# Seven-pass graph network: edge gathers, one-hot window sums, node updates

A Trainium2 kernel in raw Bass, and a series of changes to it. Each change is traced through the code, then its result is given.

In each fast pass Pool gathers table rows for five 128-edge tiles at a time into nine slots of `BIG`, and every gather adds 16 to `gathered[s]`. DVE builds one-hot matrices in `OH` and in the spline passes scales the rows in place; PE multiplies rows by one-hots into the PSUM window `WIN` and adds to `chunk_done`; ACT copies each finished window to `STG`. `chunk_done` starts with nine credits and holds Pool back from a slot until PE has summed its previous chunk. On Pool the last unit of an odd `z.units` runs with a constant index, and gathers of padding tiles at or past `z.filled`, at most four by the assertion and all in slot 8, are skipped; `rows_landed` subtracts them from the waits. Node updates trail the edge units by `z.lag`.

## The inputs

The reference program's inputs, by name, type and shape:

~~~text
x: float32 [12500, 64]
src: int32 [212500]
dst: int32 [212500]
edge_attr_16: float32 [212500, 16]
edge_attr_2: float32 [212500, 2]
edge_attr_32: float32 [212500, 32]
L0_gnn_weights: float32 [2, 25, 64, 64]
L0_gnn_roots: float32 [2, 64, 64]
L0_gnn_biases: float32 [2, 64]
L0_gnn_final_w: float32 [64, 192]
L0_gnn_final_b: float32 [64]
L2_gnn_mW1: float32 [160, 128]
L2_gnn_mb1: float32 [128]
L2_gnn_mW2: float32 [128, 64]
L2_gnn_mb2: float32 [64]
L2_gnn_uW1: float32 [128, 128]
L2_gnn_ub1: float32 [128]
L2_gnn_uW2: float32 [128, 64]
L2_gnn_ub2: float32 [64]
L3_gnn_W0: float32 [64, 144]
L3_gnn_b0: float32 [64]
L3_gnn_W1: float32 [64, 144]
L3_gnn_b1: float32 [64]
L3_gnn_W2: float32 [64, 144]
L3_gnn_b2: float32 [64]
L3_gnn_g0: float32 [64]
L3_gnn_be0: float32 [64]
L3_gnn_g1: float32 [64]
L3_gnn_be1: float32 [64]
~~~

## The kernel

This version passes the check below. Parts that the changes do not touch are left out, as marked.

~~~python
import concourse.bass as bass
from concourse import mybir
from contextlib import ExitStack
P = 128
F = 64
CT = 5
CHUNKS = 3
TILES = CT * CHUNKS
UNIT = 3
SLOTS = UNIT * CHUNKS
AHEAD = 2
PAIR = 2
RING = PAIR * UNIT
PARTS = 3
NB = 3
ROWS_STEP = NB * P
TAIL = 2
PAIRS = 20
PAIR_W = 2 * F
CELL_W = 2 * PAIR_W
CAT_E = 17
SUM0_W = CELL_W + CAT_E
FEAT_E = 32
HID = 128
QW = P - FEAT_E
EPS = 1e-5
F32 = mybir.dt.float32
I32 = mybir.dt.int32
ALU = mybir.AluOpType
ACT = mybir.ActivationFunctionType
AX = mybir.AxisListType
class Sizes:
    def __init__(self, nodes, edges):
        self.nodes = nodes
        self.groups = -(-edges // (TILES * P * UNIT)) * UNIT
        self.tiles = self.groups * TILES
        self.chunks = self.groups * CHUNKS
        self.units = self.groups // UNIT
        self.rows = -(-(nodes + 1 + P) // ROWS_STEP) * ROWS_STEP
        self.blocks = self.rows // P
        self.steps = self.blocks // NB
        self.lag = self.units - self.steps + TAIL
        self.zero_from = ROWS_STEP * (self.steps - TAIL)
        self.filled = -(-edges // P)
        assert self.tiles - self.filled < CT
class Links:
    def __init__(self, dve, done, step, per_step):
        self.dve, self.done, self.base, self.per_step, self.n = dve, done, step * per_step, per_step, 0
    def __call__(self, instruction):
        self.n += 1
        instruction.then_inc(self.done, 1)
        self.dve.wait_ge(self.done, self.base + self.n)
    def end(self):
        assert self.n == self.per_step, (self.n, self.per_step)
def gnn_program(nc, z, t):
    with ExitStack() as ctx:
        def sb(name, shape, dt=F32):
            return ctx.enter_context(nc.sbuf_tensor(name, shape, dt))
        def dram(name, shape, dt=F32):
            return nc.dram_tensor(name, shape, dt).ap()
# ... lines 61 to 63 left out
        def sem(name):
            if name not in named:
                named[name] = ctx.enter_context(nc.semaphore(name))
            return named[name]
        t_cell = [dram(f"t_cell{l}", (z.rows * PAIRS, PAIR_W)) for l in range(2)]
        t_gcn = dram("t_gcn", (z.rows, F))
# ... lines 70 to 81 left out
        X = sb("X", [P, z.blocks, F])
        H = sb("H", [P, z.blocks, F])
        REL = sb("REL", [P, z.tiles])
        S17 = sb("S17", [P, z.blocks, CAT_E])
        INVD = sb("INVD", [P, z.blocks])
        DINV = sb("DINV", [P, z.blocks])
        MASK = sb("MASK", [P, z.blocks])
        FLAG = sb("FLAG", [P, 1], I32)
        IOTA = sb("IOTA", [P, P])
        PIDX = sb("PIDX", [P, 1])
        TRASH = sb("TRASH", [P, 1])
        IDENT = sb("IDENT", [P, P])
        LOWER = sb("LOWER", [P, P])
        CARRY = sb("CARRY", [P, P])
        DELTA = sb("DELTA", [P, z.groups])
        ROW0 = sb("ROW0", [P, P])
        ONES = sb("ONES", [P, P])
        CELLS = sb("CELLS", [P, z.tiles + RING * TILES], I32)
        SRCS = sb("SRCS", [P, z.tiles + RING * TILES], I32)
        INT = sb("INT", [P, max(P, z.blocks)], I32)
        TINY = sb("TINY", [P, 8, NB])
        SMALL = sb("SMALL", [P, 4])
        STAT = sb("STAT", [P, 4, F])
        CHUNKB = sb("CHUNKB", [P, z.chunks])
        WBASE = sb("WBASE", [P, z.chunks], I32)
        QSLOT = sb("QSLOT", [P, z.chunks])
        WK = sb("WK", [2 * F, 25 * F])
        RFW = [sb(f"RFW{l}", [F + 1, 2 * F]) for l in range(2)]
# ... lines 110 to 117 left out
        WDS = sb("WDS", [2 * F, 3, F])
        WE = sb("WE", [CAT_E, 3, F])
        GAM = sb("GAM", [P, 2, F])
        BET = sb("BET", [P, 2, F])
        OH = sb("OH", [P, CHUNKS, CT * P])
        IDX = sb("IDX", [P, RING, TILES], I32)
        COEF = sb("COEF", [P, UNIT, TILES * 4])
        EA = sb("EA", [P, UNIT, TILES * CAT_E])
        STG = sb("STG", [P, SUM0_W])
        SIDX = sb("SIDX", [P, 1], I32)
        QIDX = sb("QIDX", [P, 1], I32)
        QG = sb("QG", [P, HID])
        ROWS = sb("ROWS", [P, P])
        AG = sb("AG", [P, NB * SUM0_W])
        ST = sb("ST", [P, NB, P])
        HT = sb("HT", [P, NB * P])
        XC = sb("XC", [P, NB, F])
        SQ = sb("SQ", [P, NB, F])
        RO = sb("RO", [P, NB, F])
        SE = sb("SE", [P, NB, CAT_E])
        TP = sb("TP", [P, NB, HID])
        TQ = sb("TQ", [P, NB, HID])
        UT = sb("UT", [HID, NB * P])
        T17 = UT
        SLOT_W = CT * SUM0_W
        XW_W = PAIRS * PAIR_W
        g_end = SLOTS * SLOT_W
        big_end = g_end + max(3 * XW_W, z.blocks * F + 2 * F)
        BIG = sb("BIG", [P, big_end])
        DSTF = BIG[:, SLOT_W:SLOT_W + z.tiles]
        SLOTF = BIG[:, SLOT_W + z.tiles:SLOT_W + 2 * z.tiles]
        SLOTI = BIG[:, SLOT_W + 2 * z.tiles:SLOT_W + 3 * z.tiles].bitcast(I32)
        COEFT = BIG[:, big_end - 4 * z.tiles:big_end]
        coeft = COEFT.rearrange("p (t s) -> p t s", s=4)
        XW = {"n0": [BIG[:, big_end - (3 - n) * XW_W:big_end - (2 - n) * XW_W] for n in range(3)],
              "n1": [BIG[:, big_end - (3 - n) * XW_W:big_end - (2 - n) * XW_W] for n in range(3)]}
        def slot(s, width, stride):
            tiles = BIG[:, s * SLOT_W:s * SLOT_W + CT * stride].rearrange("p (j w) -> p j w", w=stride)
            return tiles[:, :, 0:width]
        extra = [BIG[:, s * SLOT_W + CT * HID:s * SLOT_W + 2 * CT * HID] for s in range(SLOTS)]
        RR = [extra[c].bitcast(I32) for c in range(CHUNKS)]
        SZ = [extra[CHUNKS + c] for c in range(CHUNKS)]
        QM = [extra[2 * CHUNKS + c][:, 0:HID] for c in range(CHUNKS)]
        strides = [SUM0_W, SUM0_W, F, HID, F, F, F]
        def sums(width):
            return AG[:, 0:NB * width].rearrange("p (b c) -> p b c", c=width)
        PS = ctx.enter_context(nc.psum_tensor("PS", [P, 8 * 512], F32))
        def bank(b, cols, rows=P):
            return PS[0:rows, b * 512:b * 512 + cols]
        def blocks_of(ap, width):
            return ap.rearrange("p (b w) -> p b w", w=width)
        WIN, ROW = bank(0, SUM0_W), bank(6, P)
        PIOTA = bank(1, P)
        PCOEF = [PS[:, 512 + P + gi * TILES * 4:512 + P + (gi + 1) * TILES * 4] for gi in range(UNIT)]
        HIDP = bank(2, CT * HID)
        TB = {"n0": 2, "n1": 4, "n2": 2, "n3": 2, "n4": 5, "n5": 2, "n6": 2, "n7": 2}
        RF = bank(6, NB * 2 * F)
        FB = bank(4, NB * F)
        CELL0 = 3
        PQ0 = 3
        AGG = bank(6, NB * F)
        YB = bank(4, NB * F)
        UB = bank(7, NB * P)
        T17B = 3
        MB = bank(4, NB * F)
        MOMENTS = bank(7, 2 * F)
        FIRST = PS[:, 7 * 512 + 2 * F:7 * 512 + 3 * F]
# ... lines 185 to 188 left out
        def since(ph, what):
            return z.steps * sum(per_step[what][:int(ph[1:])])
        phase_done = sem("phase_done")
        flag_ready = sem("flag_ready")
# ... lines 193 to 195 left out
        ea_copied, coef_copied = sem("ea_copied"), sem("coef_copied")
        gathered = [sem(f"gathered{s}") for s in range(SLOTS)]
        list_ready, idx_in = sem("list_ready"), sem("idx_in")
        coef_in = [sem(f"coef_in{s}") for s in range(UNIT)]
# ... lines 200 to 208 left out
        CREDIT_CHUNKS = SLOTS
        CREDIT_STORE = 16
        block = ctx.enter_context(nc.Block())
        def per_route(eng, flag, fast, slow):
            with eng.If(flag):
                fast()
            with eng.Else():
                slow()
        def all_units(eng, body, node):
            with eng.Fori(0, z.lag) as u:
                for s in range(SLOTS):
                    body(u, s, False, False)
            for s in range(SLOTS):
                body(z.lag, s, False, False)
                node(s, 0)
            with eng.Fori(z.lag + 1, z.units - 1) as u:
                for s in range(SLOTS):
                    body(u, s, False, False)
                    node(s, u - z.lag)
            for s in range(SLOTS):
                body(z.units - 1, s, False, True)
                node(s, z.units - 1 - z.lag)
        def edged_units(eng, body, node):
            for s in range(SLOTS):
                body(0, s, True, False)
            with eng.Fori(1, z.lag) as u:
                for s in range(SLOTS):
                    body(u, s, False, False)
            with eng.Fori(z.lag, z.units - 1) as u:
                for s in range(SLOTS):
                    body(u, s, False, False)
                    node(s, u - z.lag)
            last = z.units - 1
            for s in range(SLOTS):
                body(last, s, False, True)
                node(s, last - z.lag)
        def units_of(lo, hi, eng, unit):
            if lo < hi and lo % PAIR:
                unit(lo, lo // PAIR, 1)
                lo += 1
            if lo + 1 < hi:
                with eng.Fori(lo // PAIR, hi // PAIR) as w:
                    for h in range(PAIR):
                        unit(w * PAIR + h, w, h)
            if hi > lo and hi % PAIR:
                unit(hi - 1, hi // PAIR, 0)
        def paired_units(eng, body, node):
            def early(u, w, h):
                for s in range(SLOTS):
                    body(u, s, w, h, False, PAIR)
            def late(u, w, h):
                for s in range(SLOTS):
                    body(u, s, w, h, False, PAIR)
                    node(s, u - z.lag)
            for s in range(SLOTS):
                body(0, s, 0, 0, True, PAIR)
            units_of(1, z.lag, eng, early)
            units_of(z.lag, z.units - PAIR, eng, late)
            for u in range(z.units - PAIR, z.units):
                for s in range(SLOTS):
                    body(u, s, u // PAIR, u % PAIR, False, z.units - 1 - u)
                    node(s, u - z.lag)
        def tail_steps(node):
            for k in range(z.steps - TAIL, z.steps):
                for s in range(SLOTS):
                    node(s, k)
        def every_step(eng, node):
            for s in range(SLOTS):
                node(s, 0)
            with eng.Fori(1, z.steps - 1) as k:
                for s in range(SLOTS):
                    node(s, k)
            for s in range(SLOTS):
                node(s, z.steps - 1)
        def is_step(k, at):
            return isinstance(k, int) and k == at
        def corner_pairs(v):
            row = bank(CELL0 + v, 5 * F)
            return bass.AP(row.tensor, row.offset, [row.ap[0], [F, 4], [1, 2 * F]])
        def cell_buffer(ph, b):
            return XW[ph][b % len(XW[ph])]
        def pairs_of(ph, b, v):
            return cell_buffer(ph, b).rearrange("p (u v c) -> p v u c", u=4, v=5)[:, v, :, :]
        def free_cells(eng, ph, k, b):
            n = len(XW[ph])
            mine = len(range(b % n, NB, n))
            eng.wait_ge(sem(f"{ph}_cells_stored{b % n}"), (k * mine + b // n + 1) * 16)
        def rows_landed(n, u, s):
            whole = CT * (z.units * n + u + 1)
            if s < SLOTS - 1:
                return 16 * whole
            ended = n + 1 if is_step(u, z.units - 1) else n
            return 16 * (whole - ended * (z.tiles - z.filled))
        def blocks_in(q):
            return slice(z.blocks * q // PARTS, z.blocks * (q + 1) // PARTS)
        def hold(eng):
            eng.sem_inc(turn_sem, 1)
        def load_flag(eng):
            eng.wait_ge(flag_ready, 1)
            return eng.value_load(FLAG[0:1, 0:1], min_val=0, max_val=1)
        @block.sync
        def _(sp):
            loaded, zeroed = sem("loaded"), sem("zeroed")
            todo = [(REL[:, :].bitcast(I32), t["dst"]), (SLOTI, t["src"]), (SRCS[:, 0:z.tiles], t["src"]),
                    (X[:, :, :].rearrange("p b f -> p (b f)")[:, 0:z.tiles * 2], t["ea2"]),
                    (WK[0:F, :], t["wk0"]), (WK[F:2 * F, :], t["wk0"]), (FW2[:, :], t["fw"][2 * F:3 * F, :]),
                    (MW1[0:F, 0:HID], t["mw1"][0:F, :]), (MW1[0:F, HID:2 * HID], t["mw1"][F:2 * F, :]),
                    (MW1[F:F + 1, HID:2 * HID], t["mb1"]),
# ... lines 317 to 341 left out
            def zero(acc, start):
                width = acc.shape[1]
                rows = acc[start:, :].rearrange("(b p) c -> p b c", p=P)
                none = AG[:, 0:width].unsqueeze(1).to_broadcast([P, (z.rows - start) // P, width])
                sp.dma_start(rows, none).then_inc(zeroed, 16)
# ... lines 347 to 371 left out
            def cells_stored(ph):
                n = len(XW[ph])
                for b in range(n):
                    sp.wait_ge(sem(f"{ph}_cells_stored{b}"), 16 + 16 * z.steps * len(range(b, NB, n)))
                    hold(sp)
# ... lines 377 to 384 left out
            def store_rows(ph, table, k, source, what, ready, credit=0):
                sp.wait_ge(ready, k + 1 + credit)
                hold(sp)
                sp.dma_start(table.rearrange("(b p) c -> p b c", p=P)[:, bass.ds(k * NB, NB), :],
                             source).then_inc(sem(f"{ph}_{what}_stored"), 16)
# ... lines 390 to 441 left out
                def body(u, s, first, last):
                    c, gi = s % CHUNKS, s // CHUNKS
                    g = u * UNIT + gi
                    if kind == "spline" and c == 0 and not (last and gi + AHEAD >= UNIT):
                        if not (first and gi == 0):
                            sp.wait_ge(coef_copied, gb + g)
                            hold(sp)
                            if n == 0:
                                sp.wait_ge(ea_copied, g)
                                hold(sp)
                        load_coefficients(g + AHEAD, (gi + AHEAD) % UNIT)
                def node(s, k):
                    node_slot(n, s, k, CREDIT_STORE + 16 * (gb + (k + z.lag) * UNIT - 1))
# ... lines 455 to 468 left out
            def slow_pass(n):
# ... lines 470 to 479 left out
                def body(i, first):
                    if not first:
                        sp.wait_ge(gathered[0], 16 * (tb + i))
                        hold(sp)
                    sp.dma_start(IDX[:, 0, 0:1], lists[:, bass.ds(i, 1)]).then_inc(idx_in, 16)
                    if not first:
                        sp.wait_ge(chunk_done, CREDIT_CHUNKS + tb + i)
                        hold(sp)
                    if kind == "spline":
                        sp.dma_start(COEF[:, 0, 0:4], coef_d[:, bass.ds(i * 4, 4)]).then_inc(coef_in[0], 16)
                    if n == 0:
                        sp.dma_start(EA[:, 0, 0:CAT_E], t["ea17"].rearrange("p t c -> p (t c)")
                                     [:, bass.ds(i * CAT_E, CAT_E)]).then_inc(ea_in[0], 16)
                    if kind == "mlp":
                        if not first:
                            sp.wait_ge(qg_in, 16 * i)
                            hold(sp)
                        sp.dma_start(QIDX[:, :], t["dst"][:, bass.ds(i, 1)]).then_inc(qidx_in, 16)
                        sp.dma_start(SZ[0][QW:P, 0:P], t["ef"][:, bass.ds(i * P, P)]).then_inc(ef_in[0], 16)
                if kind == "mlp":
                    sp.dma_start(QM[0][QW:P, :], t["mw1"][2 * F:2 * F + FEAT_E, :]).then_inc(sem("mwe_in"), 16)
                body(0, True)
                with sp.Fori(1, z.tiles) as i:
                    body(i, False)
                sp.wait_ge(scattered, 16 * z.tiles * (n + 1))
                hold(sp)
                every_step(sp, lambda s, k: node_slot(n, s, k, CREDIT_STORE))
            with sp.Fori(0, z.steps) as k:
                for b in range(NB):
                    store_cells("n0", k, b)
# ... lines 510 to 514 left out
        def _(pool):
# ... lines 516 to 522 left out
            nc.gpsimd.tensor_copy(MASK[:, :], INT[:, 0:z.blocks]).then_inc(sem("iota_ready"), 1)
            flag = load_flag(pool)
            def fast_pass(n):
                kind, table, width, acc = passes[n]
                cb, gb = z.chunks * n, z.groups * n
                def unit(u, w, h):
                    for s in range(SLOTS):
                        at = h * UNIT + s // CHUNKS
                        if s % CHUNKS == 0:
                            pool.wait_ge(list_ready, gb + u * UNIT + s // CHUNKS + 1)
                        pool.wait_ge(chunk_done, cb + u * SLOTS + s + 1)
                        hold(pool)
                        to = slot(s, width, strides[n])
                        for j in range(CT):
                            column = s % CHUNKS * CT + j
                            if isinstance(u, int) and (u * SLOTS + s) * CT + j >= z.filled:
                                continue
                            nc.gpsimd.indirect_dma_start(
                                to[:, j, :], None, table,
                                bass.IndirectOffsetOnAxis(ap=IDX[:, at, column:column + 1], axis=0)
                            ).then_inc(gathered[s], 16)
                units_of(0, z.units, pool, unit)
            def slow_pass(n):
                kind, table, width, acc = passes[n]
                tb = z.tiles * n
                def scatter(j):
                    pool.wait_ge(win_staged, tb + j + 2)
                    pool.wait_ge(slots_staged, tb + j + 1)
                    hold(pool)
                    nc.gpsimd.indirect_dma_start(acc, bass.IndirectOffsetOnAxis(ap=SIDX[:, 0:1], axis=0),
                                                 STG[:, 0:acc.shape[1]], None, compute_op=ALU.add
                                                 ).then_inc(scattered, 16)
                def body(i, first):
                    pool.wait_ge(idx_in, 16 * (tb + i + 1))
                    if not first:
                        pool.wait_ge(chunk_done, CREDIT_CHUNKS + tb + i)
                    hold(pool)
                    nc.gpsimd.indirect_dma_start(
                        slot(0, width, strides[n])[:, 0, :], None, table,
                        bass.IndirectOffsetOnAxis(ap=IDX[:, 0, 0:1], axis=0)).then_inc(gathered[0], 16)
                    if kind == "mlp":
                        pool.wait_ge(qidx_in, 16 * (i + 1))
                        hold(pool)
                        nc.gpsimd.indirect_dma_start(QG[:, :], None, t_q, bass.IndirectOffsetOnAxis(
                            ap=QIDX[:, 0:1], axis=0)).then_inc(qg_in, 16)
                    if not first:
                        scatter(i - 1)
                pool.wait_ge(acc_clear, 1)
                body(0, True)
                with pool.Fori(1, z.tiles) as i:
                    body(i, False)
                scatter(z.tiles - 1)
            for n in range(len(passes)):
# ... lines 576 to 578 left out
        def _(pe):
            pe.wait_ge(sem("dst_ready"), 1)
            nc.tensor.matmul(bank(7, z.chunks), ROW0[:, :], DSTF.rearrange("p (c j) -> p c j", j=CT)[:, :, 0],
                             start=True, stop=True).then_inc(sem("base_ps"), 1)
            pe.wait_ge(sem("misfits_ready"), 1)
            nc.tensor.matmul(bank(7, 1), ONES[:, :], SMALL[:, 0:1], start=True, stop=True
                             ).then_inc(sem("misfits_ps"), 1)
            pe.sem_inc(chunk_done, CREDIT_CHUNKS)
            flag = load_flag(pe)
            def turn(ph, k, r, rounds, src, cols, to=None, waits=True):
                if waits:
                    pe.wait_ge(sem(f"stage{r}"), since(ph, f"stage{r}") + k + 1)
                hold(pe)
                b0 = (TB[ph] if to is None else to) * 512
                for b in range(NB):
                    last = nc.tensor.transpose(PS[0:cols, b0 + b * P:b0 + (b + 1) * P], src[:, b, 0:cols], IDENT[:, :])
                last.then_inc(sem("turned"), 1)
            def turned_back(ph, k, r, rounds):
                pe.wait_ge(sem("copied"), since(ph, "copied") + rounds * k + r + 1)
            def cells(ph, k, b):
                for v in range(5):
                    if v % 2:
                        pe.wait_ge(sem(f"{ph}_xw_dve"), 2 * (k * NB + b) + v // 2 + 1)
                    else:
                        pe.wait_ge(sem(f"{ph}_xw_act"), 3 * (k * NB + b) + v // 2 + 1)
                    half = (5 * b + v) % 2
# ... lines 605 to 614 left out
            def node_slot(n, s, k):
# ... lines 616 to 640 left out
                if n == 3:
                    if s == 1:
                        pe.wait_ge(sem("sums_in"), since(ph, "sums_in") + 16 * (k + 1))
                        turn(ph, k, 0, 2, sums(HID), P, waits=False)
                    if s == 2:
                        turned_back(ph, k, 0, 2)
# ... lines 647 to 649 left out
                    if s == 5:
                        turned_back(ph, k, 1, 2)
                        nc.tensor.matmul(UB, UW1[:, :], HT[:, :], start=True, stop=True
                                         ).then_inc(sem("n4_u_ps"), 1)
                    if s == 6:
                        pe.wait_ge(sem("n4_u_ready"), k + 1)
                        products(sem("n4_y_ps"), [UT[:, :]], [UW2[:, :]], F, lambda b: 4 * 512 + b * F)
                if n >= 4:
# ... lines 658 to 661 left out
                    if s == 3:
                        turned_back(ph, k, 1, 2)
                        products(sem(f"{ph}_m_ps"), [HT[:, :], T17[0:CAT_E, :]], [WDS[:, l, :], WE[:, l, :]], F,
                                 lambda b: 4 * 512 + b * F)
                    if l < 2 and s == 5 and is_step(k, 0):
                        pe.wait_ge(sem(f"{ph}_h_ready"), 1)
                        for b in range(NB):
                            done = nc.tensor.matmul(FIRST, ONES[:, :], H[:, b, :], start=(b == 0), stop=(b == NB - 1))
                        done.then_inc(sem(f"{ph}_first_ps"), 1)
                    if l < 2 and s == 7:
                        pe.wait_ge(sem(f"{ph}_off_ready"), k + 1)
                        for b in range(NB):
                            done = nc.tensor.matmul(MOMENTS, ONES[:, :], TP[:, b, :],
                                                    start=(is_step(k, 0) and b == 0),
                                                    stop=(is_step(k, z.steps - 1) and b == NB - 1))
                        done.then_inc(sem(f"{ph}_moments"), 1)
            def fast_pass(n):
                kind, table, width, acc = passes[n]
                out_w = acc.shape[1]
                cb, gb, ub = z.chunks * n, z.groups * n, z.units * n
                def carry(g):
                    pe.wait_ge(win_staged, gb + g + 1)
                    pe.wait_ge(carry_ready, gb + g + 1)
                    nc.tensor.matmul(WIN[:, 0:out_w], CARRY[:, :], STG[:, 0:out_w], start=True, stop=False)
                def sum_chunk(s):
                    src = slot(s, out_w, strides[n])
                    for j in range(CT):
                        last = nc.tensor.matmul(WIN[:, 0:out_w], OH[:, s % CHUNKS, j * P:(j + 1) * P], src[:, j, :],
                                                start=False, stop=(s % CHUNKS == CHUNKS - 1 and j == CT - 1))
                    last.then_inc(chunk_done, 1)
                def body(u, s, first, last):
                    c, g = s % CHUNKS, u * UNIT + s // CHUNKS
                    pe.wait_ge(oh_ready, cb + u * SLOTS + s + 1)
                    if kind == "spline":
                        pe.wait_ge(prod_ready, cb + u * SLOTS + s + 1)
                    else:
                        pe.wait_ge(gathered[s], rows_landed(n, u, s))
                    if n == 0 and c == 0:
                        pe.wait_ge(ea_copied, g + 1)
                    if c == 0:
                        carry(g)
                    sum_chunk(s)
                def sum_hidden(u, s):
                    pe.wait_ge(hid_ready, u * SLOTS + s + 1)
                    pe.wait_ge(oh_ready, cb + u * SLOTS + s + 1)
                    if s % CHUNKS == 0:
                        carry(u * UNIT + s // CHUNKS)
                    sum_chunk(s)
                def mlp_body(u, s, first, last):
                    at, c = u * SLOTS + s, s % CHUNKS
                    pe.wait_ge(oht_ready, at + 1)
                    pe.wait_ge(ef_in[c], 16 * (u * UNIT + s // CHUNKS + 1))
                    pe.wait_ge(q_in[c], 16 * (u * UNIT + s // CHUNKS + 1))
                    if not (first and s == 0):
                        pe.wait_ge(hid_added, at)
                    for j in range(CT):
                        done = nc.tensor.matmul(HIDP[:, j * HID:(j + 1) * HID], SZ[c][:, j * P:(j + 1) * P], QM[c],
                                                start=True, stop=True)
                    done.then_inc(hid_done, 1)
                    if s > 0:
# ... lines 722 to 724 left out
                def node(s, k):
                    node_slot(n, s, k)
                if kind == "mlp":
                    pe.wait_ge(sem("mwe_in"), 16 * CHUNKS)
                    edged_units(pe, mlp_body, node)
                    sum_hidden(z.units - 1, SLOTS - 1)
                else:
                    all_units(pe, body, node)
                tail_steps(node)
            def slow_pass(n):
# ... lines 735 to 737 left out
                if n == 0:
                    with pe.Fori(0, z.tiles) as i:
                        pe.wait_ge(sem("tile_staged"), i + 1)
                        nc.tensor.matmul(ROW, ROWS[:, :], IDENT[:, :], start=True, stop=True
                                         ).then_inc(sem("tile_row"), 1)
                if kind == "mlp":
                    pe.wait_ge(sem("mwe_in"), 16)
                    pe.wait_ge(sem("sz_zeroed"), 1)
                def body(i, first):
                    pe.wait_ge(row_staged, tb + i + 1)
                    nc.tensor.matmul(ROW, ROWS[:, :], IDENT[:, :], start=True, stop=True).then_inc(row_ready, 1)
                    if kind == "mlp":
                        pe.wait_ge(ef_in[0], 16 * (i + 1))
                        if not first:
                            pe.wait_ge(hid_added, i)
                        nc.tensor.matmul(HIDP[:, 0:HID], SZ[0][:, 0:P], QM[0], start=True, stop=True
                                         ).then_inc(hid_done, 1)
                        pe.wait_ge(hid_ready, i + 1)
                    pe.wait_ge(oh_ready, tb + i + 1)
                    if kind == "spline":
                        pe.wait_ge(prod_ready, tb + i + 1)
                    else:
                        pe.wait_ge(gathered[0], 16 * (tb + i + 1))
                    if n == 0:
                        pe.wait_ge(ea_copied, i + 1)
                    pe.wait_ge(win_staged, tb + i + 1)
                    nc.tensor.matmul(WIN[:, 0:out_w], OH[:, 0, 0:P], slot(0, out_w, strides[n])[:, 0, :],
                                     start=True, stop=True).then_inc(chunk_done, 1)
                body(0, True)
                with pe.Fori(1, z.tiles) as i:
# ... lines 768 to 783 left out
        def _(act):
# ... lines 785 to 789 left out
            def turned(ph, k, r, rounds, rows, to=HT, b=None):
                act.wait_ge(sem("turned"), since(ph, "turned") + rounds * k + r + 1)
                nc.scalar.activation(to[0:rows, :], bank(TB[ph] if b is None else b, NB * P, rows), copy
                                     ).then_inc(sem("copied"), 1)
            def root(ph, k):
                act.wait_ge(sem("var"), since(ph, "var") + k + 1)
                nc.scalar.activation(TINY[:, 3, :], TINY[:, 2, :], ACT.Sqrt).then_inc(sem("rstd"), 1)
            def cells(ph, k, b):
                free_cells(act, ph, k, b)
                for v in range(0, 5, 2):
                    act.wait_ge(sem(f"{ph}_xw_ps"), k * 5 * NB + 5 * b + v + 1)
                    nc.scalar.activation(pairs_of(ph, b, v), corner_pairs(v), copy).then_inc(sem(f"{ph}_xw_act"), 1)
# ... lines 802 to 846 left out
            def fast_pass(n):
# ... lines 848 to 857 left out
                def stage_window(g):
                    act.wait_ge(chunk_done, CREDIT_CHUNKS + CHUNKS * (gb + g + 1))
                    act.wait_ge(sums_landed, 16 * (gb + g) + CREDIT_STORE)
                    nc.scalar.activation(STG[:, 0:out_w], WIN[:, 0:out_w], copy).then_inc(win_staged, 1)
# ... lines 862 to 866 left out
                def copy_list(g, to):
                    nc.scalar.activation(IDX[:, to, :], lists[:, bass.ds(g * TILES, TILES)], copy
                                         ).then_inc(list_ready, 1)
                def next_list(g, h, gi, left):
                    if left >= PAIR:
                        copy_list(g + RING, h * UNIT + gi)
                def load_mlp(c, to):
                    act.dma_start(RR[to][0:QW, :], t["dst_row"][0:1, bass.ds(c * CT * P, CT * P)]
                                 .to_broadcast([QW, CT * P])).then_inc(rr_in[to], 16)
                    act.dma_start(SZ[to][QW:P, :], t["ef"][:, bass.ds(c * CT * P, CT * P)]).then_inc(ef_in[to], 16)
                    at = act.value_load(WBASE[0:1, bass.ds(c, 1)], min_val=0, max_val=z.nodes)
                    act.dma_start(QM[to][0:QW, :], t_q[bass.ds(at, QW), :]).then_inc(q_in[to], 16)
                def relu(u, s):
                    act.wait_ge(hid_added, u * SLOTS + s + 1)
                    nc.scalar.activation(slot(s, HID, HID), slot(s, HID, HID), ACT.Relu).then_inc(hid_ready, 1)
                def body(u, s, w, h, first, left):
                    c, gi = s % CHUNKS, s // CHUNKS
                    g = u * UNIT + gi
                    if n == 0 and c == 0 and not (left == 0 and gi == UNIT - 1):
                        to = (gi + 1) % UNIT
                        copy_attributes(g + 1, to, u if to > 0 else u + 1)
                    if c == CHUNKS - 1:
                        stage_window(g)
                        next_list(g, h, gi, left)
                        store_window(g)
# ... lines 892 to 911 left out
                def node(s, k):
                    node_slot(n, s, k)
# ... lines 914 to 933 left out
                def body(i, first):
                    if n == 0:
                        act.wait_ge(ea_in[0], 16 * (i + 1))
                        if not first:
                            act.wait_ge(chunk_done, CREDIT_CHUNKS + i)
                        nc.scalar.activation(slot(0, SUM0_W, SUM0_W)[:, 0, CELL_W:SUM0_W], EA[:, 0, 0:CAT_E], copy
                                             ).then_inc(ea_copied, 1)
                    if kind == "mlp":
                        act.wait_ge(hid_added, i + 1)
                        nc.scalar.activation(slot(0, HID, HID)[:, 0, :], slot(0, HID, HID)[:, 0, :], ACT.Relu
                                             ).then_inc(hid_ready, 1)
                    act.wait_ge(chunk_done, CREDIT_CHUNKS + tb + i + 1)
                    if not (n == 0 and first):
                        act.wait_ge(scattered, 16 * (tb + i))
                    nc.scalar.activation(STG[:, 0:out_w], WIN[:, 0:out_w], copy).then_inc(win_staged, 1)
                    nc.scalar.activation(SIDX[:, :], SLOTI[:, bass.ds(i, 1)], copy).then_inc(slots_staged, 1)
# ... lines 950 to 980 left out
        def _(dve):
# ... lines 982 to 984 left out
            def link(instruction):
                count[0] += 1
                instruction.then_inc(setup, 1)
                dve.wait_ge(setup, count[0])
            def bc(ap, shape):
                return ap.unsqueeze(2).to_broadcast(shape)
# ... lines 991 to 1016 left out
            def misfits(n, values, op, bound):
                bad = flat[:, 0:values.shape[1]]
                link(v.tensor_scalar(bad, values, float(bound), None, op))
                link(v.tensor_reduce(wrong[:, n:n + 1], bad, AX.X, ALU.add))
# ... lines 1021 to 1073 left out
            NF = [P, NB, F]
            def part(a, k):
                return a[:, bass.ds(k * NB, NB)]
# ... lines 1077 to 1096 left out
            def sums_arrived(ph, k):
                dve.wait_ge(sem("sums_in"), since(ph, "sums_in") + 16 * (k + 1))
                hold(dve)
            def tell(what):
                dve.sem_inc(sem(what), 1)
# ... lines 1102 to 1204 left out
            def last_slots(n, s, k):
# ... lines 1206 to 1219 left out
                if s == 4:
# ... lines 1221 to 1223 left out
                    if l < 2:
                        v.tensor_tensor(part(H, k), SQ[:, :, :], bc(part(MASK, k), NF), ALU.mult
                                        ).then_inc(sem(f"{ph}_h_ready"), 1)
                    else:
                        v.tensor_tensor(part(X, k), part(X, k), SQ[:, :, :], ALU.add).then_inc(sem("n7_x_ready"), 1)
                        link.end()
                if l < 2 and s == 6:
                    if is_step(k, 0):
                        dve.wait_ge(sem(f"{ph}_first_ps"), 1)
                        v.tensor_scalar(STAT[:, 1, :], FIRST, 1.0 / ROWS_STEP, None, ALU.mult
# ... lines 1234 to 1237 left out
                    link(v.tensor_tensor(SQ[:, :, :], part(H, k), STAT[:, 1, :].unsqueeze(1).to_broadcast(NF),
                                         ALU.subtract))
                    if not is_step(k, 0):
                        dve.wait_ge(sem(f"{ph}_moments"), k)
                    hold(dve)
# ... lines 1243 to 1246 left out
            def node_slot(n, s, k):
# ... lines 1248 to 1251 left out
                elif n == 3:
                    mlp_slots(s, k)
                else:
                    last_slots(n, s, k)
            def fast_pass(n):
                kind, table, width, acc = passes[n]
                cb, gb, ub = z.chunks * n, z.groups * n, z.units * n
                shape = [P, CT, P]
                def one_hots(u, s):
                    c, g, at = s % CHUNKS, u * UNIT + s // CHUNKS, u * SLOTS + s
                    dve.wait_ge(chunk_done, cb + at + 1 + CREDIT_CHUNKS - CHUNKS)
                    if c == 0:
                        v.tensor_scalar(CARRY[:, :], PIOTA, DELTA[:, bass.ds(g, 1)], None, ALU.is_equal
                                        ).then_inc(carry_ready, 1)
                    v.tensor_tensor(OH[:, c, :].rearrange("p (j e) -> p j e", e=P),
                                    bc(REL[:, bass.ds(at * CT, CT)], shape),
                                    PIOTA.unsqueeze(1).to_broadcast(shape), ALU.is_equal).then_inc(oh_ready, 1)
                def copy_coefficients(gi, u):
                    dve.wait_ge(coef_in[gi], 16 * (ub + u + 1))
                    v.tensor_copy(PCOEF[gi], COEF[:, gi, :]).then_inc(coef_copied, 1)
                def body(u, s, first, last):
                    one_hots(u, s)
                    if kind == "spline":
                        gi = s // CHUNKS
                        if s % CHUNKS == 0 and not (last and gi == UNIT - 1):
                            copy_coefficients((gi + 1) % UNIT, u if gi < UNIT - 1 else u + 1)
                        dve.wait_ge(gathered[s], rows_landed(n, u, s))
                        dve.wait_ge(coef_copied, gb + u * UNIT + gi + 1)
                        g = slot(s, CELL_W, SUM0_W).rearrange("p j (a f) -> p j a f", f=F)
                        w = PCOEF[gi][:, s % CHUNKS * CT * 4:(s % CHUNKS + 1) * CT * 4]
                        w = w.rearrange("p (j a) -> p j a", a=4).unsqueeze(3).to_broadcast([P, CT, 4, F])
                        v.tensor_tensor(g, g, w, ALU.mult).then_inc(prod_ready, 1)
                def add_rows(u, s):
                    dve.wait_ge(gathered[s], rows_landed(n, u, s))
                    dve.wait_ge(hid_done, u * SLOTS + s + 1)
                    rows = slot(s, HID, HID)
                    v.tensor_tensor(rows, blocks_of(HIDP, HID), rows, ALU.add).then_inc(hid_added, 1)
                def mlp_body(u, s, first, last):
                    c, at = s % CHUNKS, u * SLOTS + s
                    one_hots(u, s)
                    dve.wait_ge(rr_in[c], 16 * (u * UNIT + s // CHUNKS + 1))
                    if not (first and s < CHUNKS):
                        dve.wait_ge(hid_done, at - CHUNKS + 1)
                    v.tensor_scalar(SZ[c][0:QW, :], RR[c][0:QW, :], QSLOT[0:QW, bass.ds(at, 1)], None, ALU.is_equal
                                    ).then_inc(oht_ready, 1)
                    if s > 0:
                        add_rows(u, s - 1)
                    elif not first:
                        add_rows(u - 1, SLOTS - 1)
                def node(s, k):
                    node_slot(n, s, k)
                if kind == "mlp":
                    edged_units(dve, mlp_body, node)
                    add_rows(z.units - 1, SLOTS - 1)
                elif kind == "spline":
                    copy_coefficients(0, 0)
                    edged_units(dve, body, node)
                else:
                    all_units(dve, body, node)
                tail_steps(node)
            def slow_pass(n):
                kind, table, width, acc = passes[n]
                tb = z.tiles * n
                if n == 0:
                    with dve.Fori(0, z.tiles) as i:
                        link = Links(dve, sem("slots_dve"), i, 7)
                        col = DSTF[:, bass.ds(i, 1)]
# ... lines 1319 to 1337 left out
                def body(i, first):
                    if not first:
                        dve.wait_ge(chunk_done, CREDIT_CHUNKS + tb + i)
                    hold(dve)
                    v.tensor_copy(ROWS[:, :], SLOTF[:, bass.ds(i, 1)].to_broadcast([P, P])).then_inc(row_staged, 1)
                    dve.wait_ge(row_ready, tb + i + 1)
                    v.tensor_tensor(OH[:, 0, 0:P], ROW, DSTF[:, bass.ds(i, 1)].to_broadcast([P, P]), ALU.is_equal
                                    ).then_inc(oh_ready, 1)
                    rows = slot(0, width, strides[n])[:, 0, :]
                    if kind == "spline":
                        dve.wait_ge(gathered[0], 16 * (tb + i + 1))
                        dve.wait_ge(coef_in[0], 16 * (tb + i + 1))
                        g = rows.rearrange("p (a f) -> p a f", f=F)
                        v.tensor_tensor(g, g, bc(COEF[:, 0, 0:4], [P, 4, F]), ALU.mult).then_inc(prod_ready, 1)
                    if kind == "mlp":
                        dve.wait_ge(gathered[0], 16 * (tb + i + 1))
                        dve.wait_ge(hid_done, i + 1)
                        v.tensor_tensor(rows, HIDP[:, 0:HID], rows, ALU.add).then_inc(sem("hid_half"), 1)
                        dve.wait_ge(sem("hid_half"), i + 1)
                        dve.wait_ge(qg_in, 16 * (i + 1))
                        v.tensor_tensor(rows, rows, QG[:, :], ALU.add).then_inc(hid_added, 1)
# ... lines 1359 to 1409 left out
def kernel(**inputs):
# ... lines 1411 to 1417 left out
    def by_tile(v, fill):
        v = v.reshape(edges, -1)
        full = np.full((padded, v.shape[1]), fill, v.dtype)
        full[:edges] = v
        return np.ascontiguousarray(full.reshape(z.tiles, P, -1).transpose(1, 0, 2))
# ... lines 1423 to 1443 left out
    t = {n: nc.dram_tensor(f"in_{n}", arrays[f"in_{n}"].shape, mybir.dt.from_np(arrays[f"in_{n}"].dtype),
                           kind="ExternalInput").ap() for n in w}
    t["out"] = nc.dram_tensor("out", (z.rows, F), F32, kind="ExternalOutput").ap()
# ... lines 1447 to 1450 left out
~~~

## The check

Each version is built for the chip and then run in the instruction-level simulator with its race detector on. The run must end, and the outputs must be finite and agree with the reference within bounds. A version can fail by a data race (a PSUM bank conflict among them), a semaphore race, a deadlock, NaN or inf, wrong values, a read of memory that it has not written, or a refusal by the build. The simulator fills memory that was never written with NaN and refuses most reads of bytes that still belong to an earlier tile.

## Change 1, to the kernel above

~~~diff
--- before.py
+++ after.py
@@ -41,8 +41,6 @@
         self.steps = self.blocks // NB
         self.lag = self.units - self.steps + TAIL
         self.zero_from = ROWS_STEP * (self.steps - TAIL)
-        self.filled = -(-edges // P)
-        assert self.tiles - self.filled < CT
 class Links:
     def __init__(self, dve, done, step, per_step):
         self.dve, self.done, self.base, self.per_step, self.n = dve, done, step * per_step, per_step, 0
@@ -221,13 +219,10 @@
             for s in range(SLOTS):
                 body(z.lag, s, False, False)
                 node(s, 0)
-            with eng.Fori(z.lag + 1, z.units - 1) as u:
+            with eng.Fori(z.lag + 1, z.units) as u:
                 for s in range(SLOTS):
                     body(u, s, False, False)
                     node(s, u - z.lag)
-            for s in range(SLOTS):
-                body(z.units - 1, s, False, True)
-                node(s, z.units - 1 - z.lag)
         def edged_units(eng, body, node):
             for s in range(SLOTS):
                 body(0, s, True, False)
@@ -535,8 +530,6 @@
                         to = slot(s, width, strides[n])
                         for j in range(CT):
                             column = s % CHUNKS * CT + j
-                            if isinstance(u, int) and (u * SLOTS + s) * CT + j >= z.filled:
-                                continue
                             nc.gpsimd.indirect_dma_start(
                                 to[:, j, :], None, table,
                                 bass.IndirectOffsetOnAxis(ap=IDX[:, at, column:column + 1], axis=0)
@@ -695,7 +688,7 @@
                     if kind == "spline":
                         pe.wait_ge(prod_ready, cb + u * SLOTS + s + 1)
                     else:
-                        pe.wait_ge(gathered[s], rows_landed(n, u, s))
+                        pe.wait_ge(gathered[s], 16 * CT * (ub + u + 1))
                     if n == 0 and c == 0:
                         pe.wait_ge(ea_copied, g + 1)
                     if c == 0:
@@ -1275,14 +1268,14 @@
                         gi = s // CHUNKS
                         if s % CHUNKS == 0 and not (last and gi == UNIT - 1):
                             copy_coefficients((gi + 1) % UNIT, u if gi < UNIT - 1 else u + 1)
-                        dve.wait_ge(gathered[s], rows_landed(n, u, s))
+                        dve.wait_ge(gathered[s], 16 * CT * (ub + u + 1))
                         dve.wait_ge(coef_copied, gb + u * UNIT + gi + 1)
                         g = slot(s, CELL_W, SUM0_W).rearrange("p j (a f) -> p j a f", f=F)
                         w = PCOEF[gi][:, s % CHUNKS * CT * 4:(s % CHUNKS + 1) * CT * 4]
                         w = w.rearrange("p (j a) -> p j a", a=4).unsqueeze(3).to_broadcast([P, CT, 4, F])
                         v.tensor_tensor(g, g, w, ALU.mult).then_inc(prod_ready, 1)
                 def add_rows(u, s):
-                    dve.wait_ge(gathered[s], rows_landed(n, u, s))
+                    dve.wait_ge(gathered[s], 16 * CT * (ub + u + 1))
                     dve.wait_ge(hid_done, u * SLOTS + s + 1)
                     rows = slot(s, HID, HID)
                     v.tensor_tensor(rows, blocks_of(HIDP, HID), rows, ALU.add).then_inc(hid_added, 1)
~~~

The change issues every indirect gather in the fast pass, including those for tiles past `z.filled`, makes the `gathered[s]` waits uniform, and folds the last unit of `all_units` into its loop. Two things are to be checked: whether the `IDX` columns of the padding tiles hold valid table rows, and whether each `gathered[s]` wait equals the total posted by all gathers issued up to that unit.

ACT's `copy_list` fills 15 `IDX` columns from `lists[:, bass.ds(g * TILES, TILES)]`, and `by_tile` fills all `z.tiles` tiles of its arrays. In `slow_pass`, Pool gathers column 0 and then runs `with pool.Fori(1, z.tiles) as i:`, padding columns included, on the same `table`. So the slow route already relies on those columns being usable indices. `sum_chunk` already multiplies all five tiles, with leftover rows in the padding ones, and the kernel above passes.

Five gathers add 80 per slot and unit, 16·5·(`z.units`·n + u + 1) through unit u of pass n. The new wait `16 * CT * (ub + u + 1)`, with `ub` equal to `z.units * n`, is that number. Pool's next gather into slot s waits for `chunk_done` at `cb + u * SLOTS + s + 1`; with nine credits, PE has then summed the slot's previous chunk, so no later gather can fill the count.

In the folded unit PE's `body` reads no `last`, DVE's runs only `one_hots`, and `k` is `z.steps - 3`, while the printed `is_step` tests on `k` ask for 0 and `z.steps - 1`.

Verdict: it passes the check.

Result: the version passed the check.

## Change 2, to the kernel above

~~~diff
--- before.py
+++ after.py
@@ -221,13 +221,10 @@
             for s in range(SLOTS):
                 body(z.lag, s, False, False)
                 node(s, 0)
-            with eng.Fori(z.lag + 1, z.units - 1) as u:
+            with eng.Fori(z.lag + 1, z.units) as u:
                 for s in range(SLOTS):
                     body(u, s, False, False)
                     node(s, u - z.lag)
-            for s in range(SLOTS):
-                body(z.units - 1, s, False, True)
-                node(s, z.units - 1 - z.lag)
         def edged_units(eng, body, node):
             for s in range(SLOTS):
                 body(0, s, True, False)
~~~

The change runs the last unit of `all_units` inside the `Fori` loop instead of unrolling it after the loop with a constant index. Two things are to be checked: whether `body` and `node` need neither a constant index nor `last` set in that unit, and whether the count `rows_landed` returns there for `gathered[SLOTS - 1]` equals what the issued gathers post.

PE's `body` never reads `last`, and DVE hands `all_units` a `body` that ends after `one_hots`. In the last unit `k` is `z.steps - 3`, and the printed `is_step` tests on `k` ask for 0 and `z.steps - 1`. One use remains: PE's `body` passes `u` to `rows_landed`, where `is_step` holds only for a Python integer. Inside `Fori` it is false, so `ended` stays `n`.

Let U be `z.units`, C `z.chunks` and d the padding tiles, 0 to 4 by the assertion and taken here as at least 1. Pool skips d gathers into slot 8 in each pass. Passes 0 and 1, with stride `SUM0_W`, are spline, and PE waits there on `prod_ready`. In pass 2 PE waits for 16·(15U − 2d) while Pool has posted 16·(15U − 3d), which is 16d short.

PE therefore never sums the last of 3C chunks, and `chunk_done` stops at 9 + 3C − 1. ACT's `stage_window` for that group needs 9 + 3C. Pool's next gather into slot 8, in unit 0 of pass 3, needs `cb` + 9, also 3C + 9. Only PE's blocked matmul adds the missing one, so the circle is closed.

Verdict: it deadlocks.

Result: the version deadlocked.

~~~text
DeadlockException: Deadlock detected!
simulate(): machine quiescent with 25 timeline(s) still parked — deadlock:
  Core 0: PL waits for SP, SP waits for ACT, ACT waits for PE, PE waits for PL.
  The program has branches, so an instruction said to be still to come may never run.
  Core 0: PL is stuck at I-3359 (CompareAndBranch, just after kernel.py:549): phase_done (Sem100) is 3 and must be >= 4. SP I-996 (EventSemaphore, just before kernel.py:481) would add 1, but comes 16 instructions after I-972, where SP is stuck; 8 more instructions would add to it.
  Core 0: SP is stuck at I-972 (EventSemaphore, just before kernel.py:381): sums_landed (Sem108) is 5328 and must be >= 5344. ACT I-13427 (DMACopy, kernel.py:863) would add 16, but comes 7 instructions after I-13410, where ACT is stuck; 108 more instructions would add to it.
[cut]
~~~

## Change 3, to the kernel above

~~~diff
--- before.py
+++ after.py
@@ -535,8 +535,6 @@
                         to = slot(s, width, strides[n])
                         for j in range(CT):
                             column = s % CHUNKS * CT + j
-                            if isinstance(u, int) and (u * SLOTS + s) * CT + j >= z.filled:
-                                continue
                             nc.gpsimd.indirect_dma_start(
                                 to[:, j, :], None, table,
                                 bass.IndirectOffsetOnAxis(ap=IDX[:, at, column:column + 1], axis=0)
~~~

The change removes the test that skips indirect gathers for tiles at or past `z.filled` in the fast pass and leaves `rows_landed` as it is. Two things are to be checked: whether each `rows_landed` wait on `gathered[SLOTS - 1]` covers every gather issued into that slot, and whether the `IDX` columns of the padding tiles hold valid table rows.

In the last unit slot 8 holds the last five tiles, and d of them, 0 to 4 by the assertion and taken here as at least 1, are padding. Pool now issues all five gathers, so `gathered[8]` reaches 16·5·`z.units` in pass 0. DVE runs that unit through `edged_units` with the constant `last`, so `is_step` holds and `rows_landed` returns 16·(5·`z.units` − d). The wait is 16d below what is posted.

No wait stands between the five gathers, and they share one semaphore. The Trainium skill's page "DMA: Bandwidth & Descriptors" states that a later transfer's early engine completions can fill an earlier one's count. The value can thus be met with any of the five rows still in flight, a real tile's among them, while `v.tensor_tensor(g, g, w, ALU.mult)` rewrites the slot in place. Later passes subtract d for every ended pass and fall further short, but pass 0 comes first.

The `IDX` columns come from `lists`, and `slow_pass` gathers through every column up to `z.tiles` with the same `table`. The indices are usable; the wait alone no longer names one completion.

Verdict: it fails with a semaphore race.

Result: the version failed with a semaphore race.

~~~text
SemaphoreRace: DVE (I-21266) waits for semaphore $119 gathered8 >= 2896, which can be met by Pool (I-2183) (incremented it to 2896) and also by Pool (I-2195) (incremented it to 2960): on hardware the wait may pass after either.
~~~
